# Re-interleaving the TensorE stream of a two-layer cross-attention kernel: fillers between paired scores, regrouped value products, finer waits on the replicated layer-1 queries

A Trainium2 kernel in raw Bass, reviewed for correctness before it was run.

## The reference

~~~python
import numpy as np
import jax
import jax.numpy as jnp
def _softmax(x, axis=-1):
    return jax.nn.softmax(x, axis=axis)
def _gelu(x):
    return jax.nn.gelu(x, approximate=True)
def _silu(x):
    return jax.nn.silu(x)
def _sigmoid(x):
    return jax.nn.sigmoid(x)
def _layernorm(x, axis=-1, eps=1e-05):
    m = jnp.mean(x, axis=axis, keepdims=True)
    v = jnp.var(x, axis=axis, keepdims=True)
    return (x - m) / jnp.sqrt(v + eps)
def _scatter_add(tgt, idx, src, axis=0):
    return tgt.at[idx].add(src)
def _segment_sum(src, seg, n):
    return jax.ops.segment_sum(src, seg, n)
kernel_name = 'mk_xattn_seq_d2_seqx_r4_2d4f19'
def setup_inputs(seed: int=0):
    np.random.seed(seed)
    _w = jnp.asarray
    def _rec_inputs():
        import jax
        import jax.numpy as jnp
        _rk = jax.random.key(seed)
        x = 7.22e-05 + 1 * jax.random.normal(jax.random.fold_in(_rk, 1), (16, 100, 512), jnp.float32)
        _lenS = 100 - jax.random.randint(jax.random.fold_in(_rk, 7), (16,), 0, max(1, 100 // 4) + 1, jnp.int32)
        _lenS2 = 361 - jax.random.randint(jax.random.fold_in(_rk, 8), (16,), 0, max(1, 361 // 4) + 1, jnp.int32)
        _ctx_2048P = jax.random.normal(jax.random.fold_in(_rk, 11), (16, 16, 512), jnp.float32)
        _ctx_2048c = jax.random.dirichlet(jax.random.fold_in(_rk, 511), 0.3 * jnp.ones((16,), jnp.float32), (16, 361))
        _ctx_2048t = jnp.einsum('bsk,bkd->bsd', _ctx_2048c, _ctx_2048P)
        _ctx_2048t = _ctx_2048t * jax.lax.rsqrt(jnp.mean(jnp.square(_ctx_2048t)) + 1e-12) * 0.953939
        ctx_2048 = 4.13588e-05 + 0.999923 * (_ctx_2048t + 0.3 * jax.random.normal(jax.random.fold_in(_rk, 611), (16, 361, 512), jnp.float32))
        _validS = jnp.arange(100)[None, :] < _lenS[:, None]
        _validS2 = jnp.arange(361)[None, :] < _lenS2[:, None]
        _causal = jnp.tril(jnp.ones((100, 100), dtype=bool))
        mask_Bx1xSxS2_ff0 = jnp.where(jnp.ones((16, 1, 100, 361), dtype=bool), 0.0, -1000000000.0).astype(jnp.float32)
        mask_BxS2_bf1 = jnp.ones((16, 361), dtype=bool)
        return (x, ctx_2048, mask_Bx1xSxS2_ff0, mask_BxS2_bf1)
    x, ctx_2048, mask_Bx1xSxS2_ff0, mask_BxS2_bf1 = _rec_inputs()
    def _L0_xattn_setup():
        import jax, jax.numpy as jnp
        import numpy as np
        H = 512
        NH = 32
        KVH = 8
        HD = H // NH
        GROUPS = NH // KVH
        EPS = 1e-06
        B, L, S = (4, 256, 256)
        def _gqa_forward(hidden_state, encoder_hidden_state, encoder_attention_mask, Wq, bq, Wk, bk, Wv, bv, Wo, bo, gamma, beta):
            b, l, _ = hidden_state.shape
            s = encoder_hidden_state.shape[1]
            q = hidden_state @ Wq + bq
            k = encoder_hidden_state @ Wk + bk
            v = encoder_hidden_state @ Wv + bv
            q = q.reshape(b, l, KVH, GROUPS, HD).transpose(0, 2, 3, 1, 4)
            k = k.reshape(b, s, KVH, HD).transpose(0, 2, 1, 3)
            v = v.reshape(b, s, KVH, HD).transpose(0, 2, 1, 3)
            scale = 1.0 / jnp.sqrt(jnp.asarray(HD, q.dtype))
            scores = jnp.einsum('bkgld,bksd->bkgls', q, k) * scale
            scores = scores + encoder_attention_mask[:, :, None, :, :]
            attn = jax.nn.softmax(scores, axis=-1)
            out = jnp.einsum('bkgls,bksd->bkgld', attn, v)
            out = out.transpose(0, 3, 1, 2, 4).reshape(b, l, H)
            out = out @ Wo + bo
            x = out + hidden_state
            mu = jnp.mean(x, axis=-1, keepdims=True)
            var = jnp.var(x, axis=-1, keepdims=True)
            return (x - mu) * jax.lax.rsqrt(var + EPS) * gamma + beta
        key = jax.random.key(seed)
        ks = jax.random.split(key, 12)
        sd = 0.02
        return {'hidden_state': jax.random.normal(ks[0], (B, L, H), jnp.float32), 'encoder_hidden_state': jax.random.normal(ks[1], (B, S, H), jnp.float32), 'encoder_attention_mask': jnp.zeros((B, 1, L, S), jnp.float32), 'Wq': jax.random.normal(ks[2], (H, H), jnp.float32) * sd, 'bq': jnp.zeros((H,), jnp.float32), 'Wk': jax.random.normal(ks[3], (H, KVH * HD), jnp.float32) * sd, 'bk': jnp.zeros((KVH * HD,), jnp.float32), 'Wv': jax.random.normal(ks[4], (H, KVH * HD), jnp.float32) * sd, 'bv': jnp.zeros((KVH * HD,), jnp.float32), 'Wo': jax.random.normal(ks[5], (H, H), jnp.float32) * sd, 'bo': jnp.zeros((H,), jnp.float32), 'gamma': jnp.ones((H,), jnp.float32), 'beta': jnp.zeros((H,), jnp.float32)}
    _L0_xattn_all = _L0_xattn_setup()
    _L0_xattn_in = {k: v for k, v in _L0_xattn_all.items() if k in ('Wq', 'bq', 'Wk', 'bk', 'Wv', 'bv', 'Wo', 'bo', 'gamma', 'beta')}
    del _L0_xattn_all
    def _L1_xattn_setup():
        import jax, jax.numpy as jnp
        import numpy as np
        HIDDEN = 512
        HEADS = 16
        HEAD_DIM = HIDDEN // HEADS
        LN_EPS = 1e-05
        GATE_INIT = 0.5
        def _layer_norm(x, gamma, beta):
            mu = jnp.mean(x, axis=-1, keepdims=True)
            var = jnp.mean(jnp.square(x - mu), axis=-1, keepdims=True)
            return (x - mu) * jax.lax.rsqrt(var + LN_EPS) * gamma + beta
        key = jax.random.key(seed)
        ks = jax.random.split(key, 8)
        B, T_TEXT, T_AUDIO = (4, 512, 375)
        s = 0.02
        return {'hidden_states': jax.random.normal(ks[0], (B, T_TEXT, HIDDEN), jnp.float32), 'audio_kv': jax.random.normal(ks[1], (B, T_AUDIO, HIDDEN), jnp.float32), 'audio_attention_mask': jnp.ones((B, T_AUDIO), dtype=bool), 'Wq': jax.random.normal(ks[2], (HIDDEN, HIDDEN), jnp.float32) * s, 'Wk': jax.random.normal(ks[3], (HIDDEN, HIDDEN), jnp.float32) * s, 'Wv': jax.random.normal(ks[4], (HIDDEN, HIDDEN), jnp.float32) * s, 'Wo': jax.random.normal(ks[5], (HIDDEN, HIDDEN), jnp.float32) * s, 'ln_gamma': jnp.ones((HIDDEN,), jnp.float32), 'ln_beta': jnp.zeros((HIDDEN,), jnp.float32), 'gate': jnp.array([GATE_INIT], jnp.float32)}
    _L1_xattn_all = _L1_xattn_setup()
    _L1_xattn_in = {k: v for k, v in _L1_xattn_all.items() if k in ('Wq', 'Wk', 'Wv', 'Wo', 'ln_gamma', 'ln_beta', 'gate')}
    del _L1_xattn_all
    return {'x': x, 'ctx_2048': ctx_2048, 'mask_Bx1xSxS2_ff0': mask_Bx1xSxS2_ff0, 'mask_BxS2_bf1': mask_BxS2_bf1, 'L0_xattn_Wq': _L0_xattn_in['Wq'], 'L0_xattn_bq': _L0_xattn_in['bq'], 'L0_xattn_Wk': _L0_xattn_in['Wk'], 'L0_xattn_bk': _L0_xattn_in['bk'], 'L0_xattn_Wv': _L0_xattn_in['Wv'], 'L0_xattn_bv': _L0_xattn_in['bv'], 'L0_xattn_Wo': _L0_xattn_in['Wo'], 'L0_xattn_bo': _L0_xattn_in['bo'], 'L0_xattn_gamma': _L0_xattn_in['gamma'], 'L0_xattn_beta': _L0_xattn_in['beta'], 'L1_xattn_Wq': _L1_xattn_in['Wq'], 'L1_xattn_Wk': _L1_xattn_in['Wk'], 'L1_xattn_Wv': _L1_xattn_in['Wv'], 'L1_xattn_Wo': _L1_xattn_in['Wo'], 'L1_xattn_ln_gamma': _L1_xattn_in['ln_gamma'], 'L1_xattn_ln_beta': _L1_xattn_in['ln_beta'], 'L1_xattn_gate': _L1_xattn_in['gate']}
def reference(x, ctx_2048, mask_Bx1xSxS2_ff0, mask_BxS2_bf1, L0_xattn_Wq, L0_xattn_bq, L0_xattn_Wk, L0_xattn_bk, L0_xattn_Wv, L0_xattn_bv, L0_xattn_Wo, L0_xattn_bo, L0_xattn_gamma, L0_xattn_beta, L1_xattn_Wq, L1_xattn_Wk, L1_xattn_Wv, L1_xattn_Wo, L1_xattn_ln_gamma, L1_xattn_ln_beta, L1_xattn_gate):
    import jax
    import jax.numpy as jnp
    def _L0_xattn_ref(hidden_state, encoder_hidden_state, encoder_attention_mask, Wq, bq, Wk, bk, Wv, bv, Wo, bo, gamma, beta):
        import jax, jax.numpy as jnp
        import numpy as np
        H = 512
        NH = 32
        KVH = 8
        HD = H // NH
        GROUPS = NH // KVH
        EPS = 1e-06
        B, L, S = (4, 256, 256)
        def _gqa_forward(hidden_state, encoder_hidden_state, encoder_attention_mask, Wq, bq, Wk, bk, Wv, bv, Wo, bo, gamma, beta):
            b, l, _ = hidden_state.shape
            s = encoder_hidden_state.shape[1]
            q = hidden_state @ Wq + bq
            k = encoder_hidden_state @ Wk + bk
            v = encoder_hidden_state @ Wv + bv
            q = q.reshape(b, l, KVH, GROUPS, HD).transpose(0, 2, 3, 1, 4)
            k = k.reshape(b, s, KVH, HD).transpose(0, 2, 1, 3)
            v = v.reshape(b, s, KVH, HD).transpose(0, 2, 1, 3)
            scale = 1.0 / jnp.sqrt(jnp.asarray(HD, q.dtype))
            scores = jnp.einsum('bkgld,bksd->bkgls', q, k) * scale
            scores = scores + encoder_attention_mask[:, :, None, :, :]
            attn = jax.nn.softmax(scores, axis=-1)
            out = jnp.einsum('bkgls,bksd->bkgld', attn, v)
            out = out.transpose(0, 3, 1, 2, 4).reshape(b, l, H)
            out = out @ Wo + bo
            x = out + hidden_state
            mu = jnp.mean(x, axis=-1, keepdims=True)
            var = jnp.var(x, axis=-1, keepdims=True)
            return (x - mu) * jax.lax.rsqrt(var + EPS) * gamma + beta
        return _gqa_forward(hidden_state, encoder_hidden_state, encoder_attention_mask, Wq, bq, Wk, bk, Wv, bv, Wo, bo, gamma, beta)
    def _L1_xattn_ref(hidden_states, audio_kv, audio_attention_mask, Wq, Wk, Wv, Wo, ln_gamma, ln_beta, gate):
        import jax, jax.numpy as jnp
        import numpy as np
        HIDDEN = 512
        HEADS = 16
        HEAD_DIM = HIDDEN // HEADS
        LN_EPS = 1e-05
        GATE_INIT = 0.5
        def _layer_norm(x, gamma, beta):
            mu = jnp.mean(x, axis=-1, keepdims=True)
            var = jnp.mean(jnp.square(x - mu), axis=-1, keepdims=True)
            return (x - mu) * jax.lax.rsqrt(var + LN_EPS) * gamma + beta
        B, Tt, D = hidden_states.shape
        Ta = audio_kv.shape[1]
        scale = HEAD_DIM ** (-0.5)
        a = _layer_norm(audio_kv, ln_gamma, ln_beta)
        Q = (hidden_states @ Wq.T).reshape(B, Tt, HEADS, HEAD_DIM).transpose(0, 2, 1, 3)
        K = (a @ Wk.T).reshape(B, Ta, HEADS, HEAD_DIM).transpose(0, 2, 1, 3)
        V = (a @ Wv.T).reshape(B, Ta, HEADS, HEAD_DIM).transpose(0, 2, 1, 3)
        scores = jnp.einsum('bhtd,bhsd->bhts', Q, K) * scale
        mask = audio_attention_mask[:, None, None, :]
        scores = jnp.where(mask, scores, jnp.float32(-jnp.inf))
        attn = jax.nn.softmax(scores, axis=-1)
        out = jnp.einsum('bhts,bhsd->bhtd', attn, V)
        out = out.transpose(0, 2, 1, 3).reshape(B, Tt, D)
        out = out @ Wo.T
        return hidden_states + jnp.tanh(gate) * out
    x = _L0_xattn_ref(x, ctx_2048, mask_Bx1xSxS2_ff0, L0_xattn_Wq, L0_xattn_bq, L0_xattn_Wk, L0_xattn_bk, L0_xattn_Wv, L0_xattn_bv, L0_xattn_Wo, L0_xattn_bo, L0_xattn_gamma, L0_xattn_beta)
    x = _L1_xattn_ref(x, ctx_2048, mask_BxS2_bf1, L1_xattn_Wq, L1_xattn_Wk, L1_xattn_Wv, L1_xattn_Wo, L1_xattn_ln_gamma, L1_xattn_ln_beta, L1_xattn_gate)
    return x
_drawn_inputs = setup_inputs
def setup_inputs(seed=0):
    import zlib
    import numpy as np
    out = dict(_drawn_inputs(seed))
    spreads = {'L0_xattn_bq': (0.0, 0.8),
     'L0_xattn_bk': (0.0, 0.8),
     'L0_xattn_bv': (0.0, 0.1),
     'L0_xattn_bo': (0.0, 0.1),
     'L0_xattn_gamma': (1.0, 0.2),
     'L0_xattn_beta': (0.0, 0.1),
     'L1_xattn_ln_gamma': (1.0, 0.6),
     'L1_xattn_ln_beta': (0.0, 0.8)}
    factors = {'L0_xattn_Wq': 7.631, 'L0_xattn_Wk': 7.468, 'L1_xattn_Wq': 8.0, 'L1_xattn_Wk': 8.0}
    for name, (base, spread) in spreads.items():
        noise = np.random.default_rng([zlib.crc32(name.encode()), seed]).standard_normal(out[name].shape)
        drawn = base * np.exp(spread * noise) if base else spread * noise
        out[name] = jnp.asarray(drawn.astype(out[name].dtype))
    for name, factor in factors.items():
        out[name] = (out[name] * factor).astype(out[name].dtype)
    return out
~~~

## The kernel before

This version passed the check below.

Parts that the change does not touch are left out, as marked.

~~~python
from contextlib import ExitStack
import concourse.bass as bass
from concourse import mybir
F32 = mybir.dt.float32
F32R = mybir.dt.float32r
U8 = mybir.dt.uint8
ALU = mybir.AluOpType
ACT = mybir.ActivationFunctionType
P = 128
BIG = 3.0e38
def wait_from(engine, semaphore, count):
    if not isinstance(count, int) or count > 0:
        engine.wait_ge(semaphore, count)
def two_layer_cross_attention(nc, x_rows, x_cols, ctx_rows, ctx_cols, mask0, mask1,
                              wq0, wk0, wv0, wo0, wq1, wk1, wv1, wo1, columns, rows, identity, repeat, out):
    NB, T, D = x_rows.shape
    S = ctx_rows.shape[1]
    C = D // P
    KVH, HD0 = 8, 16
    GR = D // (KVH * HD0)
    HD1 = 32
    SC = 3
    SP = -(-S // SC)
    SE = S + (S & 1)
    SW = 364
    PW = (SC - 1) * SP + P
    NH = 48
    HALF = 8
    NHALF = NH // HALF
    NJ = 4
    NPAIR, L0P = NH // 2, 16
    ACT_OUTS, DVE_OUTS = 16, 8
    NPR = 6
# ... lines 34 to 36 left out
    with ExitStack() as ctx:
        def sb(name, shape, dt=F32):
            return ctx.enter_context(nc.sbuf_tensor(name, shape, dt))
        def sem(name):
            return ctx.enter_context(nc.semaphore(name))
# ... lines 42 to 49 left out
        COLS = sb("COLS", [P, GR + 1 + 2 * C])
        BQ0, BK0, G1, B1 = (COLS[:, 0:GR], COLS[:, GR:GR + 1], COLS[:, GR + 1:GR + 1 + C],
                            COLS[:, GR + 1 + C:GR + 1 + 2 * C])
        ROWS = sb("ROWS", [P, P + 3 * D + 1])
        BV0, BO0, G0, B0 = (ROWS[:, 0:P], ROWS[:, P:P + D], ROWS[:, P + D:P + 2 * D], ROWS[:, P + 2 * D:P + 3 * D])
        GT = ROWS[:, P + 3 * D:P + 3 * D + 1]
        ident = sb("ident", [P, P])
        mhalf = sb("mhalf", [P, SC])
        AT = sb("AT", [P, C, SW])
        TH, TL = sb("TH", [P, C, SW], F32R), sb("TL", [P, C, SW], F32R)
        CST, CMV, CVE, CRS = sb("CST", [P, SC, 6]), sb("CMV", [P, SC, 2]), sb("CVE", [P, SC]), sb("CRS", [P, SC])
        K1HL = sb("K1HL", [P, 2, 2, SW], F32R)
        K1F = sb("K1F", [P, SW])
        RSB, KB, VBC, GB, ONES = (sb("RSB", [P, SW]), sb("KB", [P, C]), sb("VBC", [P, C]), sb("GB", [P, D]),
# ... lines 64 to 66 left out
        NAT = V1
        KHL = K1HL[:, 1, :, :]
# ... lines 69 to 71 left out
        QHL = sb("QHL", [P, 2, GR, T], F32R)
        Q1S = sb("Q1S", [P, NJ, C, T], F32R)
        RP = sb("RP", [P, 2, P], F32R)
        Q0S = sb("Q0S", [P, 2, 4, GR, T], F32R)
        MK0, MU, MK1 = sb("MK0", [P, S]), sb("MU", [P, S], U8), sb("MK1", [P, S])
        PR = sb("PR", [P, NPR, PW])
        MN, SM = sb("MN", [P, NH]), sb("SM", [P, NH])
        PT = sb("PT", [P, 2, HALF, SC * T])
        DG = V0T
# ... lines 81 to 83 left out
        RSM = sb("RSM", [P, 16])
        SX = sb("SX", [P, C, P])
        RI = SX[:, :, :].rearrange("p a b -> p (a b)")
        OT = sb("OT", [P, C, T])
        R0, Y = sb("R0", [P, D]), sb("Y", [P, D])
        XT = Y[:, 0:C * T].rearrange("p (c t) -> p c t", c=C)
        YST, YMV, YVE, YRS = sb("YST", [P, 2, 6]), sb("YMV", [P, 2]), sb("YVE", [P, 1]), sb("YRS", [P, 1])
        YT = OT
        WK1_raw = WO0
        WV1_raw = PT_flat[:, WV1_AT:WV1_AT + C * D].rearrange("p (c n) -> p c n", c=C)
        k_scr = nc.dram_tensor("k_scr", (2, 2, P // 2, SW), F32, kind="Internal").ap()
        k1_scr = nc.dram_tensor("k1_scr", (2, 2, P, 2, SW), F32, kind="Internal").ap()
        q_scr = nc.dram_tensor("q_scr", (2, P, GR * T), F32, kind="Internal").ap()
        SCO = ctx.enter_context(nc.psum_tensor("SCO", [P, 3, 512], F32))
        TP = ctx.enter_context(nc.psum_tensor("TP", [P, 2, 512], F32))
        OA = ctx.enter_context(nc.psum_tensor("OA", [P, 512], F32))
        PJ = ctx.enter_context(nc.psum_tensor("PJ", [P, 2, 512], F32))
# ... lines 101 to 105 left out
        kst, kld, qld = ([sem(f"{n}{par}") for par in range(2)] for n in ("kst", "kld", "qld"))
        k1st, k1ld = ([sem(f"{n}{half}") for half in range(2)] for n in ("k1st", "k1ld"))
        qst, ost, l_id = sem("qst"), sem("ost"), sem("l_id")
        rep_id, rep_mm, rep_act, rep_dve = sem("rep_id"), sem("rep_mm"), sem("rep_act"), sem("rep_dve")
        k0w_h, v0w_h, k1w_h, v1w_h = sem("k0w_h"), sem("v0w_h"), sem("k1w_h"), sem("v1w_h")
        k0w_l, v0w_l, k1w_l, v1w_l, w_q0 = sem("k0w_l"), sem("v0w_l"), sem("k1w_l"), sem("v1w_l"), sem("w_q0")
# ... lines 112 to 126 left out
        mk1_a, mk1_b = sem("mk1_a"), sem("mk1_b")
        scored, shifted, prob = sem("scored"), sem("shifted"), sem("prob")
        pt_mm, pt_act, pt_dve = sem("pt_mm"), sem("pt_act"), sem("pt_dve")
        rcp, sums_x = sem("rcp"), sem("sums_x")
        pv, sums_t, inv, attn = sem("pv"), sem("sums_t"), sem("inv"), sem("attn")
        xb, out0_mm, res, y_st, y_mv, y_ve, y_rs = (sem("xb"), sem("out0_mm"), sem("res"), sem("y_st"),
                                                    sem("y_mv"), sem("y_ve"), sem("y_rs"))
        y_n, y_ok, yt_mm, yt_ev = sem("y_n"), sem("y_ok"), sem("yt_mm"), sem("yt_ev")
        q1_mm, q1_h, q1_l, out1_mm, fin = sem("q1_mm"), sem("q1_h"), sem("q1_l"), sem("out1_mm"), sem("fin")
        met_dve, met_pool, met_sp = sem("met_dve"), sem("met_pool"), sem("met_sp")
        def spans(counts):
            ends = {}
            at = 0
            for k in sorted(counts):
                ends[k] = (at, at + counts[k])
                at += counts[k]
            return ends
        K1_CHAIN = 2 * 3 * C - 12
        K1_EARLY = spans({17: 4, 18: 4, 19: 4, 20: 3, 21: 3, 22: 3, 23: 3})
        K1_EARLY = {p: (i + K1_CHAIN, j + K1_CHAIN) for p, (i, j) in K1_EARLY.items()}
        K1_AHEAD = K1_EARLY[23][1]
        K1_LATE = spans({0: 2, 1: 5, 2: 5})
        K1_STEPS = {p: (i + K1_AHEAD, j + K1_AHEAD) for p, (i, j) in K1_LATE.items()}
        V1_STEPS = spans({3: 4, 5: 3, 6: 5, 10: 5, 11: 5, 12: 1, 13: 5, 14: 5, 15: 3})
        FIRST_K1_STEPS = spans({2: 7, 3: 7, 4: 7, 5: 7, 6: 7, 7: 7, 8: 6})
        FIRST_V1_STEPS = spans({9: 6, 10: 6, 11: 6, 12: 6, 13: 6, 14: 4, 15: 2})
        OUT1_STEPS = {7: (0, 4), 8: (4, 8)}
        PV0_PARTS = {9: (0, 0, 3), 12: (1, 0, 3)}
        PV1_TAIL = {0: (4, 2, 6), 4: (5, 0, 6)}
        K1_BANK = (0, 1, 0, 1)
        REP_BANK = (SCO[:, 2, 0:C * T], TP[:, 0, 0:C * T], TP[:, 1, 0:C * T], SCO[:, 0, 0:C * T])
        def dve_copies(p):
            return p % 4 == 1 if p < L0P else p % 2 == 1
        def copied_out(b, p):
            done = sum(dve_copies(q) for q in range(p + 1))
            if dve_copies(p):
                return pt_dve, DVE_OUTS * b + done
            return pt_act, ACT_OUTS * b + p + 1 - done
        def head0(k):
            return k % 2, 2 * (k // 16) + k // 2 % 2, k // 8 % 2, k // 4 % 2
        def flat(w):
            return w[:, :, :].rearrange("p c n -> p (c n)")
        block = ctx.enter_context(nc.Block())
        @block.sync
        def _(sp):
            def load_ctx_cols(q):
                sp.dma_start(AT[:, :, 0:S], ctx_cols[q]).then_inc(l_ct, 16)
# ... lines 174 to 178 left out
            def spread_heads0(q):
# ... lines 180 to 189 left out
                for par in range(2):
                    for hl in range(2):
                        src = q_scr[hl, 64 * par:64 * par + 64, :].rearrange("(d i) t -> d (i t)", i=4)
                        for copy in range(2):
                            at = 64 * par + 32 * hl + 16 * copy
                            dst = Q0S[at:at + 16, par, :, :, :].bitcast(F32).rearrange("d i g t -> d (i g t)")
                            sp.dma_start(dst, src).then_inc(qld[par], 16)
                    sp.wait_ge(kst[par], 16 * q + 16)
                    src = k_scr[par].rearrange("a (d i) s -> (a d) (i s)", i=4)
                    for copy in range(2):
                        at = 64 * par + 32 * copy
                        dst = K0S[at:at + 32, :, :].bitcast(F32).rearrange("d i s -> d (i s)")
                        sp.dma_start(dst, src).then_inc(kld[par], 16)
            def store_keys1(b, m):
# ... lines 204 to 207 left out
            def load_keys1(b, half):
                sp.wait_ge(k1st[half], 32 * b + 32)
                for term in range(4):
                    src = k1_scr[term % 2, half].rearrange("(j d) m f -> d j (m f)", d=HD1)
                    dst = K1S[32 * term:32 * term + 32, :, 2 * half:2 * half + 2, :].bitcast(F32)
                    sp.dma_start(dst.rearrange("d j m s -> d j (m s)"), src).then_inc(k1ld[half], 16)
            sp.dma_start(V1_flat[:, 0:C * P], wk0.rearrange("p c n -> p (c n)")).then_inc(l_k0, 16)
            load_ctx_cols(0)
# ... lines 216 to 242 left out
            def batch(b, first):
                if not first:
                    sp.wait_ge(scored, NH * b - 8)
                    load_keys1(b, 0)
                sp.wait_ge(ct_l, b + 1)
# ... lines 248 to 259 left out
                sp.dma_start(MU[0:T, :], mask1[b + 1].partition_broadcast(T)).then_inc(l_mk1, 16)
                if not first:
                    sp.wait_ge(pv, NHALF * b)
                    sp.wait_ge(c_st, 3 * b + 3)
# ... lines 264 to 266 left out
                load_keys1(b, 1)
                if not first:
                    sp.wait_ge(fin, b)
                    sp.wait_ge(q0_mm, b + 1)
# ... lines 271 to 273 left out
                    sp.dma_start(R0[0:T, :], x_rows[b]).then_inc(l_xn, 16)
                sp.wait_ge(shifted, NH * b + 32)
                sp.dma_start(MK0[0:T, :], mask0[b + 1]).then_inc(l_mk0, 16)
                spread_heads0(b + 1)
# ... lines 278 to 280 left out
            with sp.Fori(1, NB - 1) as b:
                batch(b, False)
            sp.wait_ge(scored, NH * (NB - 1) - 8)
            load_keys1(NB - 1, 0)
            store_keys1(NB - 1, 2)
# ... lines 286 to 295 left out
        def _(pe):
# ... lines 297 to 324 left out
            def values0_transposed(q, bank=PJ[:, 1, :]):
# ... lines 326 to 328 left out
                last.then_inc(v0_tr, 1)
            def score(b, k):
                dst = SCO[0:T, k % 3, 0:SE]
                if k < 32:
                    G, j, gh, gl = head0(k)
                    pe.matmul(dst, Q0S[:, G, j, 2 * gh + gl, :], K0S[:, j, 0:SE],
                              start=True, stop=True).then_inc(scored, 1)
                else:
                    m, j = (k - 32) // 4, k % 4
                    pe.matmul(dst, Q1S[:, j, m, :], K1S[:, j, m, 0:SE], start=True, stop=True).then_inc(scored, 1)
            def transpose_probs(b, p):
                pe.wait_ge(prob, NH * b + 2 * p + 2)
                if p > 0:
                    pe.wait_ge(*copied_out(b, p - 1))
                elif not isinstance(b, int) or b > 0:
                    pe.wait_ge(*copied_out(b - 1, NPAIR - 1))
                for k in (2 * p, 2 * p + 1):
# ... lines 346 to 348 left out
                last.then_inc(pt_mm, 1)
            def out_half(b, h, parts):
                for part in parts:
                    ml, c = divmod(part, SC)
                    if part == 0:
                        pe.wait_ge(pt_act, ACT_OUTS * b + (3 * h + 3 if h < 4 else 2 * h + 6))
                        pe.wait_ge(pt_dve, DVE_OUTS * b + (h + 1 if h < 4 else 2 * h - 2))
                        if h % 2 == 0:
                            wait_from(pe, attn, 3 * b + h // 2)
                    for j in range(NJ):
                        if h < 4:
# ... lines 360 to 363 left out
                            last = pe.matmul(OA[32 * j:32 * j + 32, 0:2 * T], lhs, rhs,
                                             start=gh == 0 and c == 0, stop=gh == 1 and c == SC - 1)
                        else:
                            m = 2 * (h - 4) + ml
                            head = 4 * m + j
                            last = pe.matmul(OA[32 * j:32 * j + 32, m * T:(m + 1) * T],
                                             V1[0:SP, c, head * HD1:(head + 1) * HD1],
                                             PT[0:SP, h % 2, 4 * ml + j, c * T:(c + 1) * T],
                                             start=c == 0, stop=c == SC - 1)
                    if part == (2 if h < 4 else 5):
                        last.then_inc(pv, 1)
            def sums_transposed(b, u):
                dst = OA[:, 2 * T:4 * T] if u < 2 else PJ[:, 1, :]
                pe.wait_ge(sums_x, 3 * b + u + 1)
                for m in range(2 if u < 2 else C):
                    last = pe.transpose(dst[:, m * T:(m + 1) * T], SX[0:T, m, :], ident[0:T, 0:T])
                last.then_inc(sums_t, 1)
            def out0(b):
                for half in range(2):
# ... lines 383 to 385 left out
                    last.then_inc(out0_mm, 1)
            def out1(b, steps):
                for i in steps:
                    half, c = divmod(i, C)
# ... lines 390 to 407 left out
            def values1(b, steps):
                for i in steps:
# ... lines 410 to 413 left out
                    if i % (3 * C) == 3 * C - 1:
                        last.then_inc(v1_mm, 1)
                    elif s == SC - 1 and term == 2:
                        last.then_inc(th_free, 1)
            pe.wait_ge(pad_zero, 1)
# ... lines 419 to 436 left out
                                     start=c == 0, stop=c == C - 1)
            last.then_inc(kb_mm, 1)
            pe.wait_ge(wk_g, C)
            for c in range(C):
                last = pe.matmul(PJ[:, 0, :], ONES[:, :].to_broadcast([P, P]), WQ1[:, c, :], start=c == 0, stop=c == C - 1)
            last.then_inc(wk_cm, 1)
            def values1_bias():
                pe.wait_ge(l_v1, 16)
                for m in range(C):
                    for c in range(C):
                        last = pe.matmul(TP[:, 0, m:m + 1], WV1_raw[:, c, m * P:(m + 1) * P], B1[:, c:c + 1],
                                         start=c == 0, stop=c == C - 1)
                last.then_inc(kb_mm, 1)
            def values1_means():
                pe.wait_ge(wv_g, C)
                for c in range(C):
                    last = pe.matmul(PJ[:, 1, :], ONES[:, :].to_broadcast([P, P]), WO1[:, c, :], start=c == 0, stop=c == C - 1)
                last.then_inc(wv_cm, 1)
            def first_keys1_steps(p):
                for i in range(*FIRST_K1_STEPS.get(p, (0, 0))):
                    if i == 0:
                        pe.wait_ge(k1w_l, 1)
                    elif i == 3 * C:
                        pe.wait_ge(wv_c, C)
                    elif i == 6 * C:
                        pe.wait_ge(k1_f, 1)
                    elif i == 9 * C:
                        pe.wait_ge(k1_f, 2)
                    keys1(0, i)
            def keys1_steps(b, p):
                for i in range(*K1_STEPS.get(p, (0, 0))):
                    if i == 9 * C:
                        pe.wait_ge(k1_f, 4 * b + 2)
                    keys1(b, i)
            def values1_steps(b, first, p):
                for i in range(*(FIRST_V1_STEPS if first else V1_STEPS).get(p, (0, 0))):
                    if i == 0:
                        pe.wait_ge(k1_f, 4 * b + 3)
                        if first:
                            pe.wait_ge(v1w_l, 1)
                    elif i == 3 * C:
                        if first:
                            pe.wait_ge(k1_f, 4)
                        else:
                            pe.wait_ge(fin, b)
                    elif i == 6 * C:
                        pe.wait_ge(v1_ev, 3 * b + 1)
                    values1(b, (i,))
            def batch(b, first, more):
                for p in range(L0P):
                    if p == 0:
                        for G in range(2):
                            pe.wait_ge(kld[G], 32 * b + 32)
                            pe.wait_ge(qld[G], 64 * b + 64)
                        pe.wait_ge(v0_ev, b + 1)
                        if first:
                            pe.wait_ge(q0_zero, 2)
                    for k in (2 * p, 2 * p + 1):
                        if k >= 3 or not first:
                            pe.wait_ge(prob, NH * b + k - 2)
                        score(b, k)
                    if p in PV1_TAIL and not first:
                        h, i, j = PV1_TAIL[p]
                        out_half(b - 1, h, range(i, j))
                    if p in PV0_PARTS:
                        h, i, j = PV0_PARTS[p]
                        out_half(b, h, range(i, j))
                        if p == 12:
                            sums_transposed(b, 0)
                    if p == 5 and not first:
                        pe.wait_ge(k1_f, 4 * b + 4)
                        sums_transposed(b - 1, 2)
                    if first:
                        first_keys1_steps(p)
                    else:
                        keys1_steps(b, p)
                    values1_steps(b, first, p)
                    if first and p == 0:
                        values1_bias()
                    elif first and p == 1:
                        pe.wait_ge(q0_l, 4)
                        values1_means()
                    elif first and p == 2:
                        pe.wait_ge(kb_ev, 1)
                        pe.wait_ge(vb_ev, 1)
                        pe.wait_ge(rs_ev, 1)
                    if p in OUT1_STEPS and not first:
                        if p == 7:
                            pe.wait_ge(attn, 3 * b)
                        out1(b - 1, range(*OUT1_STEPS[p]))
                    if p >= 2:
                        transpose_probs(b, p - 2)
                    elif not first:
                        transpose_probs(b - 1, NPAIR - 2 + p)
                out_half(b, 2, range(3))
                if more:
                    pe.wait_ge(l_xt, 16 * b + 32)
                    pe.wait_ge(v1_ev, 3 * b + 2)
                    queries0(range(4))
                else:
                    pe.wait_ge(v1_ev, 3 * b + 2)
                    repeated_keys(4)
                transpose_probs(b, 14)
                if more:
                    queries0(range(4, 10))
                else:
                    repeated_keys(6)
                transpose_probs(b, 15)
                if more:
                    queries0(range(10, 16))
                else:
                    repeated_keys(6)
                out_half(b, 3, range(3))
                sums_transposed(b, 1)
                if more:
                    pe.wait_ge(prob, NH * b + 32)
                    pe.wait_ge(ct_l2, 2 * b + 4)
                    keys0(range(6))
                else:
                    repeated_keys(6)
                pe.wait_ge(attn, 3 * b + 2)
                if first:
                    pe.wait_ge(l_o, 160)
                    pe.wait_ge(rep_id, 1)
                out0(b)
                if more:
                    pe.wait_ge(ct_h2, b + 2)
                    pe.wait_ge(ct_l, b + 2)
                    keys0(range(6, 12))
                    pe.wait_ge(q0_l, 4 * b + 8)
                    values0()
                else:
                    repeated_keys(18)
                for c in range(C):
# ... lines 571 to 575 left out
                if more:
# ... lines 577 to 579 left out
                    pe.wait_ge(k0_l, b + 2)
                else:
                    repeated_keys(3)
                pe.wait_ge(yt_ev, 2 * b + 1)
# ... lines 584 to 590 left out
                if more:
                    for i in range(2, 10):
                        keys1(b + 1, i)
                else:
                    repeated_keys(6)
                pe.wait_ge(q1_h, b + 1)
                pe.wait_ge(q1_l, b + 1)
                for j in range(NJ):
                    r = slice(32 * j, 32 * j + 32)
                    for hl in range(2):
                        last = pe.matmul(REP_BANK[j], RP[r, hl, :], QHL[r, hl, :, :].rearrange("p m t -> p (m t)"),
                                         start=hl == 0, stop=hl == 1)
                    last.then_inc(rep_mm, 1)
                if more:
                    values0_transposed(b + 1)
                    for i in range(10, K1_CHAIN):
                        keys1(b + 1, i)
                else:
                    repeated_keys(6)
                for p in range(L0P, NPAIR):
                    if p == 16:
                        pe.wait_ge(rep_act, 2 * b + 2)
                        pe.wait_ge(rep_dve, 2 * b + 2)
                        pe.wait_ge(k1ld[0], 64 * b + 64)
                    elif p == 20:
                        pe.wait_ge(k1ld[1], 64 * b + 64)
                    if p > 17:
                        pe.wait_ge(prob, NH * b + 2 * p - 2)
                    score(b, 2 * p)
                    if more and p in K1_EARLY:
                        for i in range(*K1_EARLY[p]):
                            if i == 3 * C:
                                pe.wait_ge(v0_ev, b + 2)
                            elif i == 6 * C:
                                pe.wait_ge(k1_f, 4 * b + 5)
                            keys1(b + 1, i)
                    elif not more:
                        repeated_keys(3)
                    if p > 16:
                        pe.wait_ge(prob, NH * b + 2 * p - 1)
                    score(b, 2 * p + 1)
                    if p == 23:
                        if more:
                            pe.wait_ge(rs_ev, b + 2)
                        if first:
                            pe.wait_ge(gb_ev, 1)
                        out_half(b, 4, range(2))
                    if more and p == 16:
                        rstd_rows(b + 1)
                    if first and p == 20:
                        pe.wait_ge(vb_rep, 1)
                        pe.wait_ge(rs_ev, 2)
                        for c in range(C):
                            last = pe.matmul(OA[:, :], SX[:, c, :], WO1[:, c, :], start=c == 0, stop=c == C - 1)
                        last.then_inc(gb_mm, 1)
                    if p >= 18:
                        transpose_probs(b, p - 2)
            batch(0, True, True)
            with pe.Fori(1, NB - 1) as b:
                batch(b, False, True)
            batch(NB - 1, False, False)
            out_half(NB - 1, 4, range(2, 6))
            for p in (NPAIR - 2, NPAIR - 1):
                repeated_keys(4)
                transpose_probs(NB - 1, p)
            repeated_keys(4)
            out_half(NB - 1, 5, range(6))
            sums_transposed(NB - 1, 2)
            pe.wait_ge(attn, 3 * NB)
            out1(NB - 1, range(2 * C))
        @block.vector
        def _(dve):
            def split_ctx(q, c):
                dve.wait_ge(l_ct, 16 * q + 16)
                dve.tensor_copy(TH[:, c, :], AT[:, c, :]).then_inc(ct_h, 1)
                dve.wait_ge(ct_h, 2 * q + c + 1)
                dve.tensor_tensor(TL[:, c, :], AT[:, c, :], TH[:, c, :].bitcast(F32), ALU.subtract).then_inc(ct_l2, 1)
            def split_ctx_high(q):
                dve.wait_ge(l_ct, 16 * q + 16)
                dve.tensor_copy(TH[:, 2:4, :], AT[:, 2:4, :]).then_inc(ct_h2, 1)
# ... lines 671 to 698 left out
            def keys1_scaled(b, m):
# ... lines 700 to 703 left out
                dve.tensor_tensor(K1F[:, :], PJ[:, K1_BANK[m], 0:SW], RSB[:, :], ALU.mult).then_inc(k1_f, 1)
            def shift(b, k):
                dve.wait_ge(scored, NH * b + k + 1)
                dve.sem_inc(met_dve, 1)
                bank = SCO[0:T, k % 3, 0:S]
                mask, scale = (MK0, -1.0) if k < 32 else (MK1, -SCALE1)
                dve.tensor_tensor_reduce(out=bank, in0=bank, in1=mask[0:T, :], scale=scale, scalar=3.4e38,
                                         op0=ALU.add, op1=ALU.min, accum_out=MN[0:T, k:k + 1]).then_inc(shifted, 1)
# ... lines 712 to 719 left out
            def repeat_sums(b, u):
                dve.wait_ge(prob, NH * b + 16 * u + 16)
                wait_from(dve, sums_x, 3 * b + u)
                dve.reciprocal(RSM[0:T, :], SM[0:T, 16 * u:16 * u + 16]).then_inc(rcp, 1)
                wait_from(dve, attn, 3 * b + u)
                dve.wait_ge(rcp, 3 * b + u + 1)
                sums = RSM[0:T, :]
                if u < 2:
                    src = sums.rearrange("p (a g j) -> p g j a", a=2, g=2).unsqueeze(4).to_broadcast([T, 2, NJ, 2, HD0])
                    dve.tensor_copy(SX[0:T, 0:2, :].rearrange("p g (j a d) -> p g j a d", j=NJ, a=2), src)\
                        .then_inc(sums_x, 1)
                else:
                    src = sums.unsqueeze(2).to_broadcast([T, 16, HD1])
                    dve.tensor_copy(SX[0:T, :, :].rearrange("p m (j d) -> p (m j) d", j=NJ), src).then_inc(sums_x, 1)
            def unit_outputs(b, u):
                dve.wait_ge(pv, NHALF * b + 2 * u + 2)
                dve.wait_ge(inv, 3 * b + u + 1)
                n = 2 * T if u < 2 else C * T
                dst = OT[:, 2 * u:2 * u + 2, :] if u < 2 else OT[:, :, :]
                dve.tensor_tensor(dst.rearrange("p c t -> p (c t)"), OA[:, 0:n], RI[:, 0:n], ALU.mult)\
                    .then_inc(attn, 1)
            def result(b):
                dve.wait_ge(gate_t, 1)
# ... lines 743 to 792 left out
            def batch(b, first, more):
                dve.wait_ge(l_mk0, 16 * b + 16)
                for p in range(L0P):
                    if p % 4 == 0 and (p > 0 or not first):
                        if p > 0:
                            probs_out(b, p - 3)
                        else:
                            probs_out(b - 1, NPAIR - 3)
                    elif p == 2 and not first:
                        probs_out(b - 1, NPAIR - 1)
                    if first and p in (4, 6, 8, 10):
                        keys1_scaled(b, p // 2 - 2)
                    elif not first and p == 0:
                        keys1_scaled(b, 2)
                    elif not first and p == 4:
                        keys1_scaled(b, 3)
                    for k in (2 * p, 2 * p + 1):
                        shift(b, k)
                    if first and p == 0:
                        keys1_weights_low()
                    elif first and p == 1:
                        values1_centred()
                    if p == 1 and not first:
                        repeat_sums(b - 1, 2)
                    if p == 6 and not first:
                        unit_outputs(b - 1, 2)
                    if p == 9 and not first:
                        result(b - 1)
                    if p == 9:
# ... lines 822 to 863 left out
                for half in range(2):
                    cols = slice(half * (D // 2), (half + 1) * (D // 2))
                    dve.wait_ge(y_n, 2 * b + half + 1)
                    dve.scalar_tensor_tensor(out=Y[0:T, cols], in0=Y[0:T, cols], scalar=YRS[0:T, 0:1],
                                             in1=B0[0:T, cols], op0=ALU.mult, op1=ALU.add).then_inc(y_ok, 1)
                if more:
                    keys0_low(b + 1)
                dve.wait_ge(q1_h, b + 1)
                dve.tensor_tensor(QHL[:, 1, :, :].rearrange("p m t -> p (m t)"), SCO[:, 1, 0:C * T],
                                  QHL[:, 0, :, :].bitcast(F32).rearrange("p m t -> p (m t)"), ALU.subtract)\
                    .then_inc(q1_l, 1)
                for j in (1, 3):
                    dve.wait_ge(rep_mm, 4 * b + j + 1)
                    dve.tensor_copy(Q1S[:, j, :, :].rearrange("p m t -> p (m t)"), REP_BANK[j]).then_inc(rep_dve, 1)
                if more:
                    values0(b + 1)
                dve.wait_ge(mk1_b, b + 1)
                for p in range(L0P, NPAIR):
                    shift(b, 2 * p)
                    if p in (20, 22):
                        probs_out(b, p - 3)
                    elif more and p == 18:
                        keys1_scaled(b + 1, 0)
                    elif more and p == 21:
                        keys1_scaled(b + 1, 1)
                    shift(b, 2 * p + 1)
                    if first and p == 18:
                        dve.wait_ge(vb_ev, 1)
                        dve.wait_ge(inv, 2)
                        dve.tensor_copy(SX[:, :, :], VBC[:, :].unsqueeze(2).to_broadcast([P, C, P])).then_inc(vb_rep, 1)
            batch(0, True, True)
            with dve.Fori(1, NB - 1) as b:
                batch(b, False, True)
            batch(NB - 1, False, False)
            probs_out(NB - 1, NPAIR - 3)
            repeat_sums(NB - 1, 2)
            probs_out(NB - 1, NPAIR - 1)
            unit_outputs(NB - 1, 2)
            result(NB - 1)
        @block.scalar
        def _(act):
# ... lines 905 to 919 left out
            def exps(b, k):
                act.wait_ge(shifted, NH * b + k + 1)
                wait_from(act, pt_mm, NPAIR * b + k // 2 - 2)
                act.activation(PR[0:T, k % NPR, 0:S], SCO[0:T, k % 3, 0:S], ACT.Exp, bias=MN[0:T, k:k + 1],
                               scale=-1.0, accum_out=SM[0:T, k:k + 1]).then_inc(prob, 1)
            def probs_out(b, p):
                act.wait_ge(pt_mm, NPAIR * b + p + 1)
# ... lines 927 to 932 left out
            def unit_sums(b, u, width):
                act.wait_ge(sums_t, 3 * b + u + 1)
                src = OA[:, 2 * T:4 * T] if u < 2 else PJ[:, 1, 0:C * T]
                act.activation(RI[:, 0:width], src, ACT.Copy).then_inc(inv, 1)
            def values1(b, s, bank):
                act.wait_ge(v1_mm, 3 * b + s + 1)
                act.activation(V1[0:SP, s, :], bank, ACT.Copy, scale=CRS[0:SP, s:s + 1]).then_inc(v1_ev, 1)
            def keys1_high(b, m, first):
                act.wait_ge(k1_b, 4 * b + m + 1)
                if m >= 2:
                    act.wait_ge(k1st[0], 32 * b + 32)
                elif not first:
                    act.wait_ge(k1st[1], 32 * b)
                if m == 1:
# ... lines 947 to 981 left out
            def batch(b, first, more):
                for p in range(L0P + 1):
                    if p > 0:
                        exps(b, 2 * p - 2)
                        exps(b, 2 * p - 1)
                    elif not first:
                        exps(b - 1, NH - 2)
                        exps(b - 1, NH - 1)
                    if p >= 3 and (p - 3) % 4 != 1:
                        probs_out(b, p - 3)
                    elif p == 1 and not first:
                        probs_out(b - 1, NPAIR - 2)
                    if p == 6 and not first:
                        unit_sums(b - 1, 2, C * T)
                    if p == 13:
                        unit_sums(b, 0, 2 * T)
                    if first and p == 1:
                        act.wait_ge(kb_mm, 2)
                        act.activation(VBC[:, :], TP[:, 0, 0:C], ACT.Copy).then_inc(vb_ev, 1)
                    elif first and p == 3:
                        act.wait_ge(wv_c, C)
                        act.activation(flat(WV1h), PT_flat[:, WV1_AT:WV1_AT + C * D], ACT.Copy).then_inc(v1w_h, 1)
                    elif first and p in (5, 7, 9, 11):
                        keys1_high(b, (p - 5) // 2, first)
                    elif not first and p == 2:
                        keys1_high(b, 2, first)
                    elif not first and p == 5:
                        keys1_high(b, 3, first)
                    if p == 11:
                        if more:
                            act.wait_ge(c_st, 3 * b + 6)
                        values1(b, 0, PJ[0:SP, 0, :])
                    elif p == 14:
                        values1(b, 1, PJ[0:SP, 1, :])
                probs_out(b, 14)
# ... lines 1017 to 1029 left out
                act.wait_ge(q1_mm, b + 1)
                act.wait_ge(qst, 16 * b + (32 if more else 16))
                act.activation(QHL[:, 0, :, :].rearrange("p m t -> p (m t)"), SCO[:, 1, 0:C * T], ACT.Copy)\
                    .then_inc(q1_h, 1)
                for j in (0, 2):
                    act.wait_ge(rep_mm, 4 * b + j + 1)
                    act.activation(Q1S[:, j, :, :].rearrange("p m t -> p (m t)"), REP_BANK[j], ACT.Copy)\
                        .then_inc(rep_act, 1)
                for p in range(L0P + 1, NPAIR):
                    exps(b, 2 * p - 2)
# ... lines 1040 to 1060 left out
        def _(pool):
# ... lines 1062 to 1099 left out
            def batch(b, more):
                keys1_low(b, 2)
                pool.wait_ge(l_mk1, 16 * b + 16)
                wait_from(pool, shifted, NH * b)
                pool.sem_inc(met_pool, 1)
                pool.tensor_scalar(MK1[0:T, :], MU[0:T, :], -1.0, BIG, ALU.add, ALU.mult).then_inc(mk1_a, 1)
# ... lines 1106 to 1128 left out
def kernel(**inputs):
# ... lines 1130 to 1133 left out
    D, C, KVH, HD, GR = 512, 4, 8, 16, 4
# ... lines 1135 to 1165 left out
    args = [nc.dram_tensor(k, v.shape, mybir.dt.from_np(v.dtype), kind="ExternalInput").ap() for k, v in arrays.items()]
    out = nc.dram_tensor("out", x.shape, mybir.dt.float32, kind="ExternalOutput").ap()
# ... lines 1168 to 1171 left out
~~~

## The change

The change spreads TensorE's filler work more evenly. Half of each pair's key, value and output-projection steps now run between the pair's two score matmuls, so that the softmax chain on VectorE and ScalarE is fed at a steadier pace. The value products of one half are issued in one place instead of being split across batches. The first layer-1 scores wait only for the replicated query slice they use, and VectorE evacuates transposed probabilities ahead of the next shift.

~~~diff
--- before.py
+++ after.py
@@ -144,16 +144,14 @@
         K1_CHAIN = 2 * 3 * C - 12
         K1_EARLY = spans({17: 4, 18: 4, 19: 4, 20: 3, 21: 3, 22: 3, 23: 3})
         K1_EARLY = {p: (i + K1_CHAIN, j + K1_CHAIN) for p, (i, j) in K1_EARLY.items()}
         K1_AHEAD = K1_EARLY[23][1]
-        K1_LATE = spans({0: 2, 1: 5, 2: 5})
+        K1_LATE = spans({0: 4, 1: 4, 2: 4})
         K1_STEPS = {p: (i + K1_AHEAD, j + K1_AHEAD) for p, (i, j) in K1_LATE.items()}
         V1_STEPS = spans({3: 4, 5: 3, 6: 5, 10: 5, 11: 5, 12: 1, 13: 5, 14: 5, 15: 3})
         FIRST_K1_STEPS = spans({2: 7, 3: 7, 4: 7, 5: 7, 6: 7, 7: 7, 8: 6})
         FIRST_V1_STEPS = spans({9: 6, 10: 6, 11: 6, 12: 6, 13: 6, 14: 4, 15: 2})
         OUT1_STEPS = {7: (0, 4), 8: (4, 8)}
-        PV0_PARTS = {9: (0, 0, 3), 12: (1, 0, 3)}
-        PV1_TAIL = {0: (4, 2, 6), 4: (5, 0, 6)}
         K1_BANK = (0, 1, 0, 1)
         REP_BANK = (SCO[:, 2, 0:C * T], TP[:, 0, 0:C * T], TP[:, 1, 0:C * T], SCO[:, 0, 0:C * T])
         def dve_copies(p):
             return p % 4 == 1 if p < L0P else p % 2 == 1
@@ -451,10 +449,13 @@
                 pe.wait_ge(wv_g, C)
                 for c in range(C):
                     last = pe.matmul(PJ[:, 1, :], ONES[:, :].to_broadcast([P, P]), WO1[:, c, :], start=c == 0, stop=c == C - 1)
                 last.then_inc(wv_cm, 1)
-            def first_keys1_steps(p):
-                for i in range(*FIRST_K1_STEPS.get(p, (0, 0))):
+            def halved(span, part):
+                at = (span[0] + span[1] + 1) // 2
+                return range(span[0], at) if part == 0 else range(at, span[1])
+            def first_keys1_steps(p, part):
+                for i in halved(FIRST_K1_STEPS.get(p, (0, 0)), part):
                     if i == 0:
                         pe.wait_ge(k1w_l, 1)
                     elif i == 3 * C:
                         pe.wait_ge(wv_c, C)
@@ -462,15 +463,15 @@
                         pe.wait_ge(k1_f, 1)
                     elif i == 9 * C:
                         pe.wait_ge(k1_f, 2)
                     keys1(0, i)
-            def keys1_steps(b, p):
-                for i in range(*K1_STEPS.get(p, (0, 0))):
+            def keys1_steps(b, p, part):
+                for i in halved(K1_STEPS.get(p, (0, 0)), part):
                     if i == 9 * C:
                         pe.wait_ge(k1_f, 4 * b + 2)
                     keys1(b, i)
-            def values1_steps(b, first, p):
-                for i in range(*(FIRST_V1_STEPS if first else V1_STEPS).get(p, (0, 0))):
+            def values1_steps(b, first, p, part):
+                for i in halved((FIRST_V1_STEPS if first else V1_STEPS).get(p, (0, 0)), part):
                     if i == 0:
                         pe.wait_ge(k1_f, 4 * b + 3)
                         if first:
                             pe.wait_ge(v1w_l, 1)
@@ -490,28 +491,38 @@
                             pe.wait_ge(qld[G], 64 * b + 64)
                         pe.wait_ge(v0_ev, b + 1)
                         if first:
                             pe.wait_ge(q0_zero, 2)
-                    for k in (2 * p, 2 * p + 1):
-                        if k >= 3 or not first:
-                            pe.wait_ge(prob, NH * b + k - 2)
-                        score(b, k)
-                    if p in PV1_TAIL and not first:
-                        h, i, j = PV1_TAIL[p]
-                        out_half(b - 1, h, range(i, j))
-                    if p in PV0_PARTS:
-                        h, i, j = PV0_PARTS[p]
-                        out_half(b, h, range(i, j))
-                        if p == 12:
-                            sums_transposed(b, 0)
+                    if p >= 2 or not first:
+                        pe.wait_ge(prob, NH * b + 2 * p - 2)
+                    score(b, 2 * p)
+                    if first:
+                        first_keys1_steps(p, 0)
+                    else:
+                        keys1_steps(b, p, 0)
+                    values1_steps(b, first, p, 0)
+                    if p in OUT1_STEPS and not first:
+                        if p == 7:
+                            pe.wait_ge(attn, 3 * b)
+                        out1(b - 1, halved(OUT1_STEPS[p], 0))
+                    if p == 4 and not first:
+                        out_half(b - 1, 5, range(6))
+                    elif p == 9:
+                        out_half(b, 0, range(3))
+                    if p >= 1 or not first:
+                        pe.wait_ge(prob, NH * b + 2 * p - 1)
+                    score(b, 2 * p + 1)
+                    if p == 12:
+                        out_half(b, 1, range(3))
+                        sums_transposed(b, 0)
                     if p == 5 and not first:
                         pe.wait_ge(k1_f, 4 * b + 4)
                         sums_transposed(b - 1, 2)
                     if first:
-                        first_keys1_steps(p)
+                        first_keys1_steps(p, 1)
                     else:
-                        keys1_steps(b, p)
-                    values1_steps(b, first, p)
+                        keys1_steps(b, p, 1)
+                    values1_steps(b, first, p, 1)
                     if first and p == 0:
                         values1_bias()
                     elif first and p == 1:
                         pe.wait_ge(q0_l, 4)
@@ -520,16 +531,13 @@
                         pe.wait_ge(kb_ev, 1)
                         pe.wait_ge(vb_ev, 1)
                         pe.wait_ge(rs_ev, 1)
                     if p in OUT1_STEPS and not first:
-                        if p == 7:
-                            pe.wait_ge(attn, 3 * b)
-                        out1(b - 1, range(*OUT1_STEPS[p]))
+                        out1(b - 1, halved(OUT1_STEPS[p], 1))
                     if p >= 2:
                         transpose_probs(b, p - 2)
                     elif not first:
                         transpose_probs(b - 1, NPAIR - 2 + p)
-                out_half(b, 2, range(3))
                 if more:
                     pe.wait_ge(l_xt, 16 * b + 32)
                     pe.wait_ge(v1_ev, 3 * b + 2)
                     queries0(range(4))
@@ -545,8 +553,9 @@
                 if more:
                     queries0(range(10, 16))
                 else:
                     repeated_keys(6)
+                out_half(b, 2, range(3))
                 out_half(b, 3, range(3))
                 sums_transposed(b, 1)
                 if more:
                     pe.wait_ge(prob, NH * b + 32)
@@ -608,11 +617,12 @@
                 else:
                     repeated_keys(6)
                 for p in range(L0P, NPAIR):
                     if p == 16:
+                        pe.wait_ge(rep_act, 2 * b + 1)
+                        pe.wait_ge(k1ld[0], 64 * b + 64)
+                    elif p == 17:
                         pe.wait_ge(rep_act, 2 * b + 2)
-                        pe.wait_ge(rep_dve, 2 * b + 2)
-                        pe.wait_ge(k1ld[0], 64 * b + 64)
                     elif p == 20:
                         pe.wait_ge(k1ld[1], 64 * b + 64)
                     if p > 17:
                         pe.wait_ge(prob, NH * b + 2 * p - 2)
@@ -625,17 +635,21 @@
                                 pe.wait_ge(k1_f, 4 * b + 5)
                             keys1(b + 1, i)
                     elif not more:
                         repeated_keys(3)
+                    if p == 16:
+                        pe.wait_ge(rep_dve, 2 * b + 1)
+                    elif p == 17:
+                        pe.wait_ge(rep_dve, 2 * b + 2)
                     if p > 16:
                         pe.wait_ge(prob, NH * b + 2 * p - 1)
                     score(b, 2 * p + 1)
                     if p == 23:
                         if more:
                             pe.wait_ge(rs_ev, b + 2)
                         if first:
                             pe.wait_ge(gb_ev, 1)
-                        out_half(b, 4, range(2))
+                        out_half(b, 4, range(6))
                     if more and p == 16:
                         rstd_rows(b + 1)
                     if first and p == 20:
                         pe.wait_ge(vb_rep, 1)
@@ -648,9 +662,8 @@
             batch(0, True, True)
             with pe.Fori(1, NB - 1) as b:
                 batch(b, False, True)
             batch(NB - 1, False, False)
-            out_half(NB - 1, 4, range(2, 6))
             for p in (NPAIR - 2, NPAIR - 1):
                 repeated_keys(4)
                 transpose_probs(NB - 1, p)
             repeated_keys(4)
@@ -878,12 +891,12 @@
                 if more:
                     values0(b + 1)
                 dve.wait_ge(mk1_b, b + 1)
                 for p in range(L0P, NPAIR):
-                    shift(b, 2 * p)
                     if p in (20, 22):
                         probs_out(b, p - 3)
-                    elif more and p == 18:
+                    shift(b, 2 * p)
+                    if more and p == 18:
                         keys1_scaled(b + 1, 0)
                     elif more and p == 21:
                         keys1_scaled(b + 1, 1)
                     shift(b, 2 * p + 1)
~~~

## The check

The check is the build for the chip, then a run in the instruction-level simulator with its race detector on. The run must end, and the outputs must be finite and agree with the reference within bounds. The ways it can end:

A. it passes
B. a data race: two accesses to the same memory (SBUF, PSUM or DRAM) that nothing orders, a PSUM bank conflict among them
C. a semaphore race: a wait that different increments can meet, or an increment or clear that is not ordered with a wait and can change what the wait sees
D. deadlock or hang: instructions wait on each other for ever, whether the build finds the cycle, the simulator stops, or the run times out
E. NaN or inf turns up in an output or on the way
F. wrong values: finite, but they differ from the reference by more than the check allows
G. a read of memory that was never written or still holds another tile's data, or an access out of bounds
H. the build refuses the kernel: no space, an operand or instruction that the hardware rules do not allow, or a check of the builder such as low-precision accumulation
I. the chip stops the program with an error

## The review, before the run

**Score ring.** `score(b, 2 * p)` waits for `prob` at `NH*b + 2p - 2`, and the odd score for `NH*b + 2p - 1`. Both equal the old `k - 2`. In the first batch, k = 0..2 go without a wait and k = 3 waits for 1, as before. Safe.

**New waits between the two scores of a pair.** A hang needs such a wait to depend on `score(2p+1)` or on other TensorE work behind the wait.
- p = 4: `out_half(b - 1, 5, ...)` needs all 16 ScalarE and 8 VectorE copies of b-1. The last, pair 23, is transposed at p = 1 and copied by VectorE at p = 2.
- p = 7: `attn >= 3b` comes from VectorE at p = 6, from pv (p = 4) and `sums_t` (p = 5).
- p = 10: `fin >= b` comes from `result(b - 1)` after shift(19).
- First batch: step 24 (p = 5) needs `k1_f` 1, produced before shift(8). Step 36 (p = 7) needs 2, produced before shift(12).
- First batch, p = 9: `v1w_l` has its producer in omitted lines. Its high half is made by ScalarE at p = 3, so a late producer is unlikely.

**Step counts.** `halved` partitions each span without gap or overlap. `K1_LATE` still totals 12, covering steps 36..47.

**Value products.** `out_half(b, 4, range(6))` at p = 23 waits for `pt_act` 16b+14 and `pt_dve` 8b+6, which is pairs 16..19. Those are transposed by p = 21 and copied without needing later scores. pv still rises once per half, in order 0..5. `V1[:, 2]` is written by ScalarE long before the `prob` counts already awaited. Moving half 2 next to half 3 keeps one accumulation open in `OA`, guarded by `attn >= 3b+1`.

**VectorE reorder.** `probs_out(b, 17)` before shift(40) needs the transpose at PE p = 19. `probs_out(b, 19)` before shift(44) needs the one at p = 21. Neither needs the delayed shift. Safe.

**Replicated queries: least trust.** The old code waited at p = 16 for `rep_act` 2b+2 and `rep_dve` 2b+2, so all four slices were copied before any layer-1 score. The new waits follow the `Q1S` operand: j=0 for k=32, j=1 for k=33, j=2 for k=34, j=3 for k=35. That is right for the operand, but the old waits also protected the source banks:

`REP_BANK = (SCO[:, 2, ...], TP[:, 0, ...], TP[:, 1, ...], SCO[:, 0, ...])`

Scores write `SCO[0:T, k % 3, 0:SE]`.
- k=32 goes to bank 2, the source of j=0. It waits for `rep_act` 2b+1, so it is safe.
- k=33 goes to bank 0, the source of j=3. VectorE copies `for j in (1, 3)`, so `rep_dve` 2b+1 reports only j=1. The j=3 copy is counted by 2b+2, which is now awaited only at p = 17 before k=35.
- k=34 goes to bank 1, drained under `q1_h` and `q1_l`. Safe.
- The first transpose into `TP` comes at p = 18, after every rep wait. Safe.

After the j=1 copy ends, VectorE begins reading `SCO[:, 0, 0:400]`. TensorE is released at the same moment to write `SCO[0:100, 0, 0:362]`. Nothing else orders them: p = 16 has no `prob` wait before the odd score, and no `K1_EARLY` steps exist there. A count of 2b+1 cannot imply the second copy. This happens in every batch, beginning with batch 0.

The Trainium skill's PSUM page says TensorE and VectorE on one bank and quadrant at once raise a collision error instead of stalling. Without detection, `Q1S[:, 3]` would receive score data. The race detector should report the unordered pair first.

A 0.02, B 0.92, C 0.01, D 0.03, E 0.003, F 0.01, G 0.003, H 0.002, I 0.002

Forecast: B

## The result

The version failed with a data race.

~~~text
PsumBankConflict: PSUM bank conflict (core 0): PE WRITE(SCO) and the earlier DVE READ(SCO) both use PSUM bank 0, partitions 0-31, and nothing orders them: the earlier instruction is DVE instruction #142 and engine PE is only synchronized with DVE instructions through #141. Two engines may not access one 2048-byte PSUM bank within the same 32-partition quadrant at the same time, reads included and whether or not their bytes overlap (here partitions 0-127 on DVE and 0-99 on PE): the bank is one single-ported RAM per partition and the hardware does not arbitrate. On trn2 the NEFF runs to completion and NRT reports TRAINIUM_NC_ERROR_TYPE_PSUM_COLLISION (NRT_EXEC_COMPLETED_WITH_ERR, code 1004), a colliding read can return corrupted data and a colliding Activation or DVE write is mostly dropped; measured for every pairing of a PE write, an Activation read or write and a DVE read or write in one block, clean across quadrants and across banks. Order the two with a semaphore wait, or put them on different banks. (neuron-cc's scheduler fences such pairs, in a pass concourse does not run; Tile serializes the accesses to each PSUM bank.)
Prior Instruction I-2806 : DVE TensorCopy wait:S[rep_mm]>=4 out=[dt.float32r@Q1S_set+1200:[[1600, 128], [1, 400]]] in=[dt.float32@SCO_set:[[1536, 128], [1, 400]]]  update:S[rep_dve]++1
Current Instruction I-903 :  PE Matmult wait:S[rep_dve]>=1 out=[dt.float32@SCO_set:[[1536, 100], [1, 362]]] in=[dt.float32r@K1S_set+1456:[[5824, 128], [1, 362]], dt.float32r@Q1S_set+400:[[1600, 128], [1, 100]]] start_tensor_calc=True stop_tensor_calc=True tile_size=(128, 128) tile_position=(0, 0)  update:S[scored]++1
~~~

## The repair

A later version passed the same check. Against the failing version:

~~~diff
--- before.py
+++ after.py
@@ -146,19 +146,19 @@
         K1_EARLY = {p: (i + K1_CHAIN, j + K1_CHAIN) for p, (i, j) in K1_EARLY.items()}
         K1_AHEAD = K1_EARLY[23][1]
         K1_LATE = spans({0: 4, 1: 4, 2: 4})
         K1_STEPS = {p: (i + K1_AHEAD, j + K1_AHEAD) for p, (i, j) in K1_LATE.items()}
         V1_STEPS = spans({3: 4, 5: 3, 6: 5, 10: 5, 11: 5, 12: 1, 13: 5, 14: 5, 15: 3})
         FIRST_K1_STEPS = spans({2: 7, 3: 7, 4: 7, 5: 7, 6: 7, 7: 7, 8: 6})
         FIRST_V1_STEPS = spans({9: 6, 10: 6, 11: 6, 12: 6, 13: 6, 14: 4, 15: 2})
         OUT1_STEPS = {7: (0, 4), 8: (4, 8)}
         K1_BANK = (0, 1, 0, 1)
-        REP_BANK = (SCO[:, 2, 0:C * T], TP[:, 0, 0:C * T], TP[:, 1, 0:C * T], SCO[:, 0, 0:C * T])
+        REP_BANK = (SCO[:, 2, 0:C * T], SCO[:, 0, 0:C * T], TP[:, 1, 0:C * T], TP[:, 0, 0:C * T])
         def dve_copies(p):
             return p % 4 == 1 if p < L0P else p % 2 == 1
         def copied_out(b, p):
             done = sum(dve_copies(q) for q in range(p + 1))
             if dve_copies(p):
                 return pt_dve, DVE_OUTS * b + done
             return pt_act, ACT_OUTS * b + p + 1 - done
         def head0(k):
             return k % 2, 2 * (k // 16) + k // 2 % 2, k // 8 % 2, k // 4 % 2
~~~

## Why

**The lines.** Before the change, PE waited at p = 16 for `rep_act` and `rep_dve` at `2 * b + 2`. All four replicated slices had then left PSUM before any layer-1 score. The change waits only for the slice the next score reads: `rep_dve` at `2 * b + 1` before k = 33, and `2 * b + 2` at p = 17 before k = 35.

The old wait had a second duty. The replicated queries lie in

`REP_BANK = (SCO[:, 2, 0:C * T], TP[:, 0, 0:C * T], TP[:, 1, 0:C * T], SCO[:, 0, 0:C * T])`

and scores reuse the `SCO` banks through `dst = SCO[0:T, k % 3, 0:SE]`. Score 33 reads slice j = 1 but writes bank 33 % 3 = 0. Bank 0 is the source of slice j = 3.

**The order of events.** VectorE copies `for j in (1, 3)`, with one `rep_dve` increment per copy. The first increment says only that j = 1 has left `TP` bank 0. It releases PE to write `SCO` bank 0 while VectorE goes on to read that bank for j = 3.

The message fits term by term.
- The DVE TensorCopy waits for `S[rep_mm]>=4`, which is 4b + j + 1 with b = 0 and j = 3. It writes `Q1S_set+1200`, which is 3 × 400, and reads `SCO_set` at bank 0.
- The Matmult waits for `S[rep_dve]>=1`, which is 2b + 1 with b = 0. Its operands are at `K1S_set+1456` (1 × 4 × 364) and `Q1S_set+400` (1 × 400), so j = 1 and k = 33 in batch 0.
- "only synchronized with DVE instructions through #141" while the reader is #142 matches a wait met by the j = 1 copy, which comes just before the j = 3 copy.

Nothing else orders the two. The `prob` wait before the odd score starts at `if p > 16`, and p = 16 has no `K1_EARLY` entry. The byte ranges also overlap: the write covers partitions 0-99, columns 0-361, and the read covers partitions 0-127, columns 0-399. It is thus a plain write-after-read hazard as well as a bank conflict.

**The repair.** One line changes. `REP_BANK` exchanges entries 1 and 3, so j = 1 now lies in `SCO` bank 0 and j = 3 in `TP` bank 0. The wait for `2 * b + 1` before k = 33 now covers both the operand `Q1S[:, 1]` and the bank being overwritten. Slice j = 0 already had this property: it lies in `SCO` bank 2, and k = 32 writes bank 2.

Slice j = 3 is drained by `rep_dve` at `2 * b + 2`, awaited at p = 17. The next `transpose_probs` into `TP` comes at p = 18. The four pairs of replication matmuls are issued with no wait between them, so exchanging two of their targets needs no new wait.

This is a cure, because a real wait now orders the read before the write, and the finer waits stay. Restoring `rep_dve` at `2 * b + 2` before k = 33 should also order the pair, at the price of a longer wait; not run.

**What had no part.** The repair leaves untouched the halved fillers, the moved `out_half` calls, `K1_LATE` and the VectorE reorder. The version containing all of them passed.

**Not settled.** The run stopped at the first conflict, in batch 0. By the code the same pair recurs in every later batch, except perhaps the last, where `repeated_keys(3)` runs between the two scores and its body is left out; no run shows it. The bodies of `rstd_rows` and `repeated_keys` and the destination in `transpose_probs` are left out, so their banks rest on the passing run alone.

## On a chip

It would do harm on a chip if the two accesses overlap, which can happen because the increment that releases the matmul comes just before VectorE's next copy. The Trainium skill's PSUM page reports that a TensorE write beside a VectorE read in one bank and quadrant ends the run with error 1004 and mostly gives the reader wrong data, and here the matmul can also overwrite columns still being read. No chip run of this kernel is shown.

## The review in hindsight

The forecast and the place were both right. The deciding step was to ask what the dropped wait protected besides the operand: "That is right for the operand, but the old waits also protected the source banks". Setting `REP_BANK` beside `k % 3`, score by score, then showed that k = 33 lands on the source of j = 3, while `rep_dve` at 2b+1 reports only j = 1. It also checked that neither a `prob` wait nor filler steps order the pair at p = 16.

One clearance was wider than its evidence: "The first transpose into `TP` comes at p = 18, after every rep wait. Safe." That speaks of `transpose_probs`, but `rstd_rows(b + 1)` runs at p = 16 and its bank is in lines left out. The later passing version shows no conflict there, so the conclusion stood.

## What to carry to other kernels

When a wait is weakened so that a consumer waits only for the slice it reads, list everything the old wait guarded. Include the PSUM bank that the released instruction will overwrite. Where one compute engine raises a semaphore by 1 per instruction in program order, a count of n names only the first n of those instructions, so check that the one reading the target bank is among them. Placing a slice in the bank that its own first consumer overwrites can let one wait serve for both operand and bank, as the repair here does for j = 1; check also that nothing writes that bank earlier.
